# A change to a kernel

A Trainium2 kernel in Tile. Each change is traced through the code before it is run; then its result is given, and at the end why.

## The inputs

From the reference program:

~~~python
kernel_name = 'mk_adj_ffn_d1_adj_512_3b07e3'
def setup_inputs(seed: int = 0):
    np.random.seed(seed)
    _w = jnp.asarray
    def _rec_inputs():
        import jax
        import jax.numpy as jnp
        _gk = jax.random.key(seed)
        x = -0.0005207 + 1.001 * jax.random.normal(jax.random.fold_in(_gk, 1), (4096, 512), jnp.float32)
        _w = (1.0 + jnp.arange(4096, dtype=jnp.float32)) ** -0.5
        _w = _w / _w.mean()
        _pij = jnp.clip(0.00390625 * _w[:, None] * _w[None, :], 0.0, 1.0)
        _a = jax.random.uniform(jax.random.fold_in(_gk, 2), (4096, 4096)) < _pij
        _af = _a.astype(jnp.float32)
        adj = _af
        return x, adj
    x, adj = _rec_inputs()
    def _L0_gnn_setup():
        import jax, jax.numpy as jnp
        import numpy as np
        N = 4096
        INPUT_DIM = 512
        KEY_DIM = 64
        OUT_DIM = 512
        N_HEADS = 8
        IDENTITY_BIAS = 0.01
        MASK_VAL = 1e+16
        def _xavier(key, shape, gain=np.sqrt(2.0)):
            std = gain * np.sqrt(2.0 / (shape[-2] + shape[-1]))
            return jax.random.normal(key, shape, dtype=jnp.float32) * np.float32(std)
        key = jax.random.key(seed)
        kx, ka, kk, kq, kv, ko = jax.random.split(key, 6)
        node_matrix = jax.random.normal(kx, (N, INPUT_DIM), dtype=jnp.float32)
        adjacency_matrix = jax.random.bernoulli(ka, 0.01, (N, N)).astype(jnp.float32)
        Wks = _xavier(kk, (N_HEADS, INPUT_DIM, KEY_DIM))
        Wqs = _xavier(kq, (N_HEADS, INPUT_DIM, KEY_DIM))
        Wvs = _xavier(kv, (N_HEADS, INPUT_DIM, KEY_DIM))
        Wo = _xavier(ko, (N_HEADS, KEY_DIM, OUT_DIM))
        return {'node_matrix': node_matrix, 'adjacency_matrix': adjacency_matrix, 'Wks': Wks, 'Wqs': Wqs, 'Wvs': Wvs, 'Wo': Wo}
    _L0_gnn_all = _L0_gnn_setup()
    _L0_gnn_in = {k: v for k, v in _L0_gnn_all.items() if k in ('Wks', 'Wqs', 'Wvs', 'Wo', )}
    del _L0_gnn_all
    def _L0_ffn_setup():
        import jax, jax.numpy as jnp
        import numpy as np
        B, T, D = (4, 2048, 512)
        E, H, K = (8, 512, 2)
        key = jax.random.key(seed)
        ks = jax.random.split(key, 8)
        s_in = 1.0 / np.sqrt(D)
        s_h = 1.0 / np.sqrt(H)
        return {'x': jax.random.normal(ks[0], (B, T, D), dtype=jnp.float32), 'Wg': jax.random.uniform(ks[1], (D, E), jnp.float32, -s_in, s_in), 'bg': jax.random.uniform(ks[2], (E,), jnp.float32, -s_in, s_in), 'W1': jax.random.uniform(ks[3], (E, D, H), jnp.float32, -s_in, s_in), 'b1': jax.random.uniform(ks[4], (E, H), jnp.float32, -s_in, s_in), 'W2': jax.random.uniform(ks[5], (E, H, H), jnp.float32, -s_h, s_h), 'b2': jax.random.uniform(ks[6], (E, H), jnp.float32, -s_h, s_h)}
    _L0_ffn_all = _L0_ffn_setup()
    _L0_ffn_in = {k: v for k, v in _L0_ffn_all.items() if k in ('Wg', 'bg', 'W1', 'b1', 'W2', 'b2', )}
    del _L0_ffn_all
    return {
        "x": x,
        "adj": adj,
        "L0_gnn_Wks": _L0_gnn_in["Wks"],
        "L0_gnn_Wqs": _L0_gnn_in["Wqs"],
        "L0_gnn_Wvs": _L0_gnn_in["Wvs"],
        "L0_gnn_Wo": _L0_gnn_in["Wo"],
        "L0_ffn_Wg": _L0_ffn_in["Wg"],
        "L0_ffn_bg": _L0_ffn_in["bg"],
        "L0_ffn_W1": _L0_ffn_in["W1"],
        "L0_ffn_b1": _L0_ffn_in["b1"],
        "L0_ffn_W2": _L0_ffn_in["W2"],
        "L0_ffn_b2": _L0_ffn_in["b2"],
    }
~~~

## The kernel

This version passes the check below. Parts that the changes do not touch are left out, as marked.

~~~python
from contextlib import ExitStack
import concourse.bass as bass
import concourse.tile as tile
from concourse import mybir
from concourse.bass import ts
from concourse.masks import make_identity
from concourse._compat import with_exitstack
F32 = mybir.dt.float32
BF16 = mybir.dt.bfloat16
I32 = mybir.dt.int32
U16 = mybir.dt.uint16
F16 = mybir.dt.float16
AF = mybir.ActivationFunctionType
ALU = mybir.AluOpType
AX = mybir.AxisListType
PSUM = bass.MemoryType.PSUM
DRAM = bass.MemoryType.DRAM
P = 128
EPS = 1e-5
IDENTITY_BIAS = 0.01
# ... lines 21 to 29 stand in the diff
@with_exitstack
def kernel_body(
    ctx: ExitStack,
# ... lines 33 to 46 left out
):
    nc = tc.nc
    dram = ctx.enter_context(tc.tile_pool(name="dram", bufs=1, space=DRAM))
    flag_d = dram.tile([1, 1], I32, name="flag_d")
    fast(tc, dram, flag_d, x, adj, Wks, Wqs, Wvs, Wo, Wg, bg, W1, b1, W2, b2, out)
    with tc.tile_pool(name="flag", bufs=1) as fp:
        flag = fp.tile([1, 1], I32, name="flag")
        nc.sync.dma_start(out=flag, in_=flag_d)
        bad = nc.values_load(
            flag[:, 0:1], min_val=0, max_val=1,
            skip_runtime_bounds_check_because="a sum of comparisons, at most 1",
# ... lines 58 to 63 left out
def _fast(ctx, tc, dram, flag_d, x, adj, Wks, Wqs, Wvs, Wo, Wg, bg, W1, b1, W2, b2, out):
    nc = tc.nc
    N, D = x.shape
    H, _, KD = Wks.shape
    E, _, HID = W1.shape
    DC = D // P
    HC = HID // P
    NT = N // P
    TB = 512
    TPB = TB // P
    NP = H * KD // P
    HD = H * KD
# ... lines 76 to 82 stand in the diff
    NB = (2 * N + E * (P - 1)) // P
    W = D + 4
    ctx.enter_context(tc.manual_schedule())
    kv_d = dram.tile([N + 1, KVW], I32, name="kv_d")
    q_d = dram.tile([P, NP, N], F32, name="q_d")
    xs_d = dram.tile([E * R + P, W], F32, name="xs_d")
    const = ctx.enter_context(tc.tile_pool(name="const", bufs=1))
    ident = const.tile([P, P], F32, name="ident")
    make_identity(nc, ident)
    eye = const.tile([P, P], F32, name="eye")
    nc.vector.tensor_scalar_mul(eye, ident, float(EYE_GAIN))
    eps = const.tile([P, 1], F32, name="eps")
    nc.vector.memset(eps, EPS)
    bits = const.tile([P, NW, 16], U16, name="bits")
    for k in range(16):
        nc.vector.memset(bits[:, :, k], 1 << k)
    below = const.tile([P, P], BF16, name="below")
# ... lines 100 to 104 left out
    ones = const.tile([P, P], BF16, name="ones")
    nc.vector.memset(ones, 1.0)
    own_words = const.tile([P, NT, NW], U16, name="own_words")
    idx = []
    for g in range(NT // GL):
# ... lines 110 to 118 stand in the diff
    nc.vector.memset(count, 0.0)
    start_e = const.tile([P, E], F32, name="start_e")
    nc.gpsimd.iota(start_e, pattern=[[R, E]], base=0, channel_multiplier=0,
                   allow_small_or_imprecise_dtypes=True)
    before = const.tile([P, E, E], F32, name="before")
# ... lines 124 to 126 left out
    blank = const.tile([P, W], F32, name="blank")
    nc.vector.memset(blank, 0.0)
    nc.gpsimd.iota(blank[:, D : D + 1].bitcast(I32), pattern=[[0, 1]], base=N,
                   channel_multiplier=1)
    def places(g, ind, lp, psp, ptag):
        t0 = g * GL
        F = [P, GL, NT]
# ... lines 134 to 136 left out
        hold = {}
        def wide(a):
            return a.unsqueeze(2).to_broadcast(F)
# ... lines 140 to 181 left out
        def outer():
            rank, shift, base = hold["rank"], hold["shift"], hold["base"]
            place = lp.tile([P, GL, NT], F32, tag="place", name=f"place_{g}")
            part = lp.tile([P, GL, NT], F32, tag="part", name=f"part_{g}")
# ... lines 186 to 216 left out
    def group_lists(g, rp, ohp, psp, ptag):
        T = max(sum(ROOM[g * GL + t]) for t in range(GL))
        B2 = NT // 2
        hold = {"oh": {}}
# ... lines 221 to 242 left out
        def quads(b2):
            if b2 == 0:
                hold["ps"] = psp.tile([P, P], F32, tag=ptag, name=f"list_{g}")
            oh = hold["oh"].pop(b2)
            for k in range(2):
                for t in range(GL):
                    nc.tensor.matmul(
# ... lines 250 to 252 left out
                        skip_group_check=True,
                    )
        def copy():
            l = rp.tile([P, P], F32, tag="l", name=f"l_{g}")
            nc.scalar.copy(l, hold["ps"])
            hold["l"] = l
# ... lines 259 to 273 left out
    with ExitStack() as s1:
        adjp = s1.enter_context(tc.tile_pool(name="adj", bufs=7))
        wp = s1.enter_context(tc.tile_pool(name="wqkv", bufs=1))
        work = s1.enter_context(tc.tile_pool(name="p1", bufs=2))
        lp = s1.enter_context(tc.tile_pool(name="places", bufs=1))
        ohp = s1.enter_context(tc.tile_pool(name="oh", bufs=5))
        rp = s1.enter_context(tc.tile_pool(name="rr", bufs=1))
        ps_t = s1.enter_context(tc.tile_pool(name="ps1t", bufs=1, space=PSUM))
        ps_m = s1.enter_context(tc.tile_pool(name="ps1m", bufs=2, space=PSUM))
        ps_w = s1.enter_context(tc.tile_pool(name="ps1w", bufs=1, space=PSUM))
# ... lines 284 to 309 left out
        def stats(i):
            st = work.tile([P, nc.vector.BN_STATS_DIM], F32, tag="stats", name=f"st_{i}")
# ... lines 312 to 317 left out
        def norm(i):
            mv, rstd = mvs.pop(i)
            nc.vector.reciprocal(rstd, rstd)
            xns[i] = work.tile([P, D], F32, tag="xn", name=f"xn_{i}")
            nc.vector.tensor_scalar(
                xns[i], xts.pop(i), mv[:, 0:1], rstd, op0=ALU.subtract, op1=ALU.mult
            )
        turning = {}
        def turn_x(i, part):
            b, t = divmod(i, TPB)
            if part == 0:
                turning[i] = ps_t.tile([P, DC, P], F32, tag="pt", name=f"pt_{i}")
            pt = turning[i]
# ... lines 331 to 367 left out
        words = wp.tile([P, NT, NT, NW], U16, name="words")
        count2 = wp.tile([P, P, 2], F16, name="count2")
        nc.gpsimd.iota(count2, pattern=[[1, P], [0, 2]], base=0, channel_multiplier=0,
                       allow_small_or_imprecise_dtypes=True)
        val_f = wp.tile([P, GL, 2, NT // 2], F32, name="val_f")
        nc.gpsimd.iota(val_f, pattern=[[0, GL], [0, 2], [P, NT // 2]], base=1,
                       channel_multiplier=1, allow_small_or_imprecise_dtypes=True)
        val = wp.tile([P, GL * NT], F16, name="val")
# ... lines 376 to 384 left out
        for g in range(NT // GL):
            rm = lp.tile([P, GL, 3], F32, name=f"room{g}")
            for t in range(GL):
# ... lines 388 to 393 stand in the diff
        inds, wst = {}, {}
        def masks(h):
            a = ats.pop(h).bitcast(BF16)
# ... lines 397 to 402 left out
            wst[h] = work.tile([P, 512], F32, tag="ws", name=f"ws_{h}")
            nc.scalar.copy(wst[h], pwd)
        def turn_masks(h):
# ... lines 406 to 408 left out
            ws = wst.pop(h)
            pt = ps_w.tile([P, 4, GL, 32], F32, tag="wT", name=f"pwt_{h}")
            for m in range(4):
                nc.tensor.transpose(
                    pt[:, m].rearrange("p t w -> p (t w)"), ws[:, ts(m, P)], ident
                )
            b0 = 4 * c
            nc.scalar.copy(words[:, b0 : b0 + 4, g * GL : (g + 1) * GL, :], pt[:, :, :, :NW])
            nc.vector.tensor_single_scalar(
                inds[g][:, :, :, b0 : b0 + 4].rearrange("p t h b -> p b t h"),
                pt[:, :, :, NW : NW + 2], 0.0, op=ALU.is_gt,
            )
            if c == g:
# ... lines 422 to 425 left out
                nc.scalar.copy(
                    own_words[:, g * GL : (g + 1) * GL, :],
                    words.rearrange("p b i w -> p (b i) w")[
                        :, o0 : o0 + (GL - 1) * (NT + 1) + 1 : NT + 1, :
                    ],
                )
# ... lines 432 to 438 stand in the diff
                    ].bitcast(I32),
                )
        jobs = {}
        def job(n, f, *args):
            jobs.setdefault(n, []).append(lambda: f(*args))
        begins = [0]
        for i in range(NT):
            begins.append(begins[-1] + (2 * DC if i < TPB else 3 * DC))
            s = begins[i]
            if i + 1 < NT:
                job(s + 5, turn_x, i + 1, 0)
                job(s + 6, turn_x, i + 1, 1)
            if i + 2 < NT:
                job(s, stats, i + 2)
                job(s + 3, norm, i + 2)
                job(s + 4, load_x, i + 3)
        for h in range(NHC):
            s = 5 + 5 * h
            job(s, masks, h)
            job(s + 1, load_a, h + 7)
# ... lines 459 to 483 left out
        job(40, extras)
        slot = 0
        def step():
            nonlocal slot
            for f in jobs.pop(slot, []):
                f()
            slot += 1
        def project_q(b, p):
            pq = ps_m.tile([P, TB], F32, tag="mm", name=f"pq_{b}_{p}")
            for c in range(DC):
                step()
                nc.tensor.matmul(
                    pq, w["q"][:, c, ts(p, P)], xTs[b][:, c, :],
                    start=(c == 0), stop=(c == DC - 1),
                )
            qT = work.tile([P, TB], F32, tag="qT", bufs=3, name=f"qT_{b}_{p}")
            nc.scalar.mul(qT, pq, KD ** -0.5)
# ... lines 501 to 507 stand in the diff
                    step()
                    nc.tensor.matmul(
# ... lines 510 to 518 stand in the diff
        for p in range(NP):
            project_q(NT // TPB - 1, p)
        while jobs:
            step()
    tail = ctx.enter_context(tc.tile_pool(name="tail", bufs=1, side="right"))
    wff = ctx.enter_context(tc.tile_pool(name="wff", bufs=1, side="right"))
    w1 = wff.tile([P, E, DC, HID], F32, name="w1")
# ... lines 526 to 580 stand in the diff
            nc.sync.dma_start(out=qs[i], in_=q_d[:, :, ts(i, P)])
        def load_xi(i):
            xs_[i] = mid.tile([P, W], F32, tag="x", bufs=8, name=f"x_{i}")
# ... lines 584 to 681 stand in the diff
        group_of = {i: g for g, m in enumerate(groups) for i in m}
        gst = {}
# ... lines 684 to 690 stand in the diff
            taken.update(n + k for k in range(length))
# ... lines 692 to 730 stand in the diff
                g = group_of[i]
                m = groups[g]
                xi = xs_[i][:, :D]
                nc.vector.tensor_add(xi, xi, hold["py"])
                nc.sync.dma_start(out=out[ts(i, P), :], in_=xi)
                if g not in gst:
                    gst[g] = small.tile([P, 2, 4], F32, tag="mvg", name=f"mvg_{g}")
                k = m.index(i)
# ... lines 739 to 754 stand in the diff
            hold = {}
            def root():
                mv = gst[g]
                var = small.tile([P, 4], F32, tag="var", name=f"var_{g}")
                nc.vector.tensor_scalar_add(var[:, :G], mv[:, 1, :G], EPS)
                half = small.tile([P, 4], I32, tag="half", name=f"half_{g}")
                nc.vector.tensor_single_scalar(
                    half[:, :G], var[:, :G].bitcast(I32), 1, op=ALU.logical_shift_right
                )
                y = small.tile([P, 4], F32, tag="root", name=f"root_{g}")
                nc.vector.tensor_scalar(
                    y[:, :G].bitcast(I32), half[:, :G], -1.0, float(RSQRT_MAGIC),
                    op0=ALU.mult, op1=ALU.add,
                )
                nc.vector.tensor_scalar_mul(var[:, :G], var[:, :G], -0.5)
                for k in range(3):
                    t = small.tile([P, 4], F32, tag="rt", name=f"rt_{g}_{k}")
# ... lines 772 to 782 left out
            def norm(k):
                xi = xs_[m[k]]
                nc.scalar.activation(
                    xi[:, :D], xi[:, :D], AF.Identity, bias=hold["shift"][:, k : k + 1],
                    scale=hold["y"][:, k : k + 1],
                )
                nc.gpsimd.iota(xi[:, D : D + 1].bitcast(I32), pattern=[[0, 1]],
                               base=m[k] * P, channel_multiplier=1)
            def flip(k):
                i = m[k]
                pt = ps_m.tile([P, DC, P], F32, tag="m", name=f"px_{i}")
# ... lines 794 to 809 left out
            def rank():
                l = hold["l"][:, :G]
                F = [P, G, E, E]
                own = l.unsqueeze(3).to_broadcast(F)
# ... lines 814 to 816 left out
                same = small.tile([P, 4, E, E], F32, tag="same", bufs=1, name=f"same_{g}")[:, :G]
# ... lines 818 to 822 left out
            def place():
# ... lines 824 to 826 left out
                upto = small_tile("upto", [5, E], BF16)
# ... lines 828 to 832 left out
            def number_places():
                chosen, upto = hold["chosen"], hold["upto"]
# ... lines 835 to 849 left out
                    hold["slot"] = small.tile(
                        [P, 2, 4], I32, tag="slot_i", bufs=3, name=f"slot_i_{g}"
                    )
# ... lines 853 to 860 left out
                nc.vector.tensor_copy(hold["slot"][:, j, :G], slot[:, j, :G])
# ... lines 862 to 867 left out
            def finish():
# ... lines 869 to 872 left out
                nc.vector.reciprocal(w2_[:, 0, :G], more[:, :G])
# ... lines 874 to 879 left out
            def scatter(k, j):
                nc.gpsimd.memset(tick, 0.0)
                s = nc.gpsimd.indirect_dma_start(
                    out=xs_d,
                    out_offset=bass.IndirectOffsetOnAxis(
                        ap=hold["slot"][:, j, k : k + 1], axis=0
                    ),
                    in_=xs_[m[k]], in_offset=None,
                )
                for t in scatters:
                    tc.declare_no_dep(s.ins, t.ins, reason="other rows")
                scatters.append(s)
            at(n, root)
            n += 1
            last = n
            for k in range(G):
                at(n, lambda k=k: norm(k))
                f = reserve(n + 1, 1)
                at(f, lambda k=k: flip(k))
                last = reserve(f + 2, 1)
                at(last, lambda k=k: gate(k))
                n = last
            n = last + 1
            at(n, rank)
            at(n + 1, place)
            n = reserve(n + 2, 2)
            at(n, number_places)
            at(n + 1, keep_places)
            at(n + 2, lambda: pick(0))
            at(n + 3, lambda: pick(1))
            at(n + 4, weigh)
            at(n + 5, finish)
            n += 6
            for k in range(G):
# ... lines 914 to 920 stand in the diff
            out=wo, in_=Wo.rearrange("h k o -> (h k) o").rearrange("(c p) o -> p c o", p=P)
        )
        S = len(steps)
        issued = 0
        def issue(upto):
            nonlocal issued
            while issued < min(upto, S):
                st = steps[issued]
                if st["k"] == 0:
                    if st["i"] == 0:
# ... lines 931 to 937 stand in the diff
            nonlocal turned
            while turned < min(S, n + 1):
# ... lines 940 to 952 stand in the diff
                    i = steps[n]["i"]
                    load_xi(i)
                    if 2 <= i < 2 + E:
                        nc.sync.dma_start(
                            out=w1[:, i - 2], in_=W1[i - 2].rearrange("(c p) f -> p c f", p=P)
# ... lines 958 to 968 stand in the diff
                w2 = w2p.tile([P, E, HC, D], F32, name="w2")
                for e in range(E):
                    nc.scalar.dma_start(
                        out=w2[:, e], in_=W2[e].rearrange("(c p) f -> p c f", p=P)
                    )
            n += 1
        pn = ps_m.tile([P, E], F32, tag="m", name="pn")
# ... lines 976 to 989 stand in the diff
        nc.vector.tensor_max(badb, fine[:, 1:2], fine[:, 0:1])
        pb = ps_m.tile([P, 1], F32, tag="m", name="pb")
        nc.tensor.matmul(pb, ones, badb, start=True, stop=True)
        bad_i = tail.tile([1, 1], I32, name="bad_i")
        nc.vector.tensor_single_scalar(bad_i, pb[:1], 0.5, op=ALU.is_gt)
        nc.sync.dma_start(out=flag_d, in_=bad_i)
        full = tail.tile([P, NT], F32, name="full")
        nc.gpsimd.iota(full, pattern=[[P, NT]], base=0, channel_multiplier=0,
                       allow_small_or_imprecise_dtypes=True)
        more = tail.tile([P, E, NT], F32, name="more")
        nc.vector.tensor_tensor(
            more, number.unsqueeze(2).to_broadcast([P, E, NT]),
            full.unsqueeze(1).to_broadcast([P, E, NT]), op=ALU.is_gt,
        )
        tiles_e = tail.tile([P, E], F32, name="tiles_e")
        nc.vector.tensor_reduce(tiles_e, more, axis=AX.X, op=ALU.add)
        none = tail.tile([P, E], F32, name="none")
        nc.vector.memset(none, 0.0)
        upto = tail.tile([P, E], F32, name="upto_e")
        nc.vector.tensor_tensor_scan(
            upto, tiles_e, none, initial=0.0, op0=ALU.add, op1=ALU.add
# ... lines 1011 to 1020 left out
        nc.vector.tensor_reduce(expert, past, axis=AX.X, op=ALU.add)
        nc.vector.tensor_mul(past, past, tiles_e.unsqueeze(1).to_broadcast([P, NB, E]))
        first = tail.tile([P, NB], F32, name="first")
        nc.vector.tensor_reduce(first, past, axis=AX.X, op=ALU.add)
# ... lines 1025 to 1042 left out
    for e in range(E):
        last = nc.values_load(
# ... lines 1045 to 1051 left out
    with ExitStack() as s4:
        work = s4.enter_context(tc.tile_pool(name="p4", bufs=2))
        bbp = s4.enter_context(tc.tile_pool(name="bb", bufs=1, side="right"))
        ps_x = s4.enter_context(tc.tile_pool(name="ps_x", bufs=2, space=PSUM))
        ps_h = s4.enter_context(tc.tile_pool(name="ps_h", bufs=2, space=PSUM))
        ps_t = s4.enter_context(tc.tile_pool(name="ps_t", bufs=2, space=PSUM))
        ps_y = s4.enter_context(tc.tile_pool(name="ps_y", bufs=2, space=PSUM))
        bb = bbp.tile([P, 2, E, D], F32, name="bb")
        for k, b_ in enumerate((b1, b2)):
# ... lines 1061 to 1073 left out
        def turn(b):
            pt = ps_x.tile([P, DC, P], F32, tag="x", name=f"pt_e{b}")
# ... lines 1076 to 1095 left out
        def turn_hidden(b):
            pt = ps_t.tile([P, HC, P], F32, tag="t", name=f"pht_{b}")
# ... lines 1098 to 1102 left out
        def second(b):
            py = ps_y.tile([P, D], F32, tag="y", name=f"py_e{b}")
# ... lines 1105 to 1139 left out
def general(ctx, tc, x, adj, Wks, Wqs, Wvs, Wo, Wg, bg, W1, b1, W2, b2, out):
    nc = tc.nc
    N, D = x.shape
    H, _, KD = Wks.shape
    E, _, HID = W1.shape
    DC = D // P
    HC = HID // P
    NT = N // P
    TB = 512
    NTB = N // TB
    TPB = TB // P
    NP = H * KD // P
    QW = 1024
    NQ = N // QW
    GT = 4
    NG = NT // GT
    const = ctx.enter_context(tc.tile_pool(name="const", bufs=1))
    dram = ctx.enter_context(tc.tile_pool(name="dram", bufs=1, space=DRAM))
    ident = const.tile([P, P], F32, name="ident")
# ... lines 1159 to 1177 left out
    def transposed(psum, dst, src, name):
        pt = psum.tile([P, DC, P], F32, tag="pt", name=f"pt_{name}")
# ... lines 1180 to 1182 left out
    with tc.tile_pool(name="kv", bufs=1) as kv:
        kT = kv.tile([P, NP, N], F32, name="kT")
        v = kv.tile([P, NT, H * KD], F32, name="v")
        with tc.tile_pool(name="wqkv", bufs=1) as wp, tc.tile_pool(
            name="p1", bufs=3
        ) as work, tc.tile_pool(name="p1b", bufs=2) as block, tc.tile_pool(
            name="ps1t", bufs=2, space=PSUM
        ) as ps_t, tc.tile_pool(name="ps1", bufs=4, space=PSUM) as ps:
# ... lines 1191 to 1198 left out
            for b in range(NTB):
# ... lines 1200 to 1207 left out
                for p in range(NP):
                    pk = ps.tile([P, TB], F32, tag="mm", name=f"pk_{b}_{p}")
# ... lines 1210 to 1231 left out
        with tc.tile_pool(name="wo", bufs=1) as wop, tc.tile_pool(
            name="adj", bufs=NQ + 1
        ) as adjp, tc.tile_pool(name="sc", bufs=2 * NQ) as scp, tc.tile_pool(
            name="pT", bufs=3
        ) as pTp, tc.tile_pool(name="p2", bufs=2) as work, tc.tile_pool(
            name="p2o", bufs=1
        ) as single, tc.tile_pool(name="small", bufs=3) as small, tc.tile_pool(
            name="ps_s", bufs=2, space=PSUM
        ) as ps_s, tc.tile_pool(name="ps_t", bufs=2, space=PSUM) as ps_t, tc.tile_pool(
            name="ps_o", bufs=1, space=PSUM
        ) as ps_o, tc.tile_pool(name="ps_e", bufs=1, space=PSUM) as ps_e:
            wo = wop.tile([P, NP, D], F32, name="wo")
# ... lines 1244 to 1266 left out
            def scores(i, h):
                pr, r0 = divmod(h * KD, P)
                if h == 0:
                    rinv[i] = work.tile([P, H], F32, tag="rinv", name=f"rinv_{i}")
                s, top = [], None
                for j in range(NQ):
                    pss = ps_s.tile([P, QW], F32, tag="s", name=f"ps_{i}_{h}_{j}")
                    for m in range(QW // 512):
                        nc.tensor.matmul(
                            pss[:, ts(m, 512)],
                            q_in[i][r0 : r0 + KD, pr, :],
                            kT[r0 : r0 + KD, pr, j * QW + m * 512 : j * QW + (m + 1) * 512],
                            start=True, stop=True,
                        )
                    sj = scp.tile([P, QW], F32, tag="s", name=f"s_{i}_{h}_{j}")
                    new = small.tile([P, 1], F32, tag=f"top{j}", name=f"top_{i}_{h}_{j}")
                    nc.vector.tensor_tensor_reduce(
                        out=sj, in0=pss, in1=bias[i][j], scale=1.0,
                        scalar=-3.0e38 if top is None else top,
                        op0=ALU.add, op1=ALU.max, accum_out=new,
                    )
                    top = new
                    s.append(sj)
                neg = small.tile([P, 1], F32, tag="neg", name=f"neg_{i}_{h}")
                nc.vector.tensor_scalar_mul(neg, top, -1.0)
                sums = small.tile([P, NQ], F32, tag="sums", name=f"sums_{i}_{h}")
                for j in range(NQ):
                    nc.scalar.activation(
                        s[j], s[j], AF.Exp, bias=neg, accum_out=sums[:, j : j + 1]
                    )
                total = small.tile([P, 1], F32, tag="total", name=f"total_{i}_{h}")
                nc.vector.reduce_sum(total, sums, axis=AX.X)
                nc.vector.reciprocal(rinv[i][:, h : h + 1], total)
                return s
# ... lines 1301 to 1330 left out
            def project(i, o):
                xt = x_in.pop(i)
                pt = ps_e.tile([P, NP, P], F32, tag="e", name=f"poT_{i}")
                for c in range(NP):
                    nc.tensor.transpose(pt[:, c, :], o[:, ts(c, P)], ident)
                oT = single.tile([P, NP, P], F32, tag="oT", name=f"oT_{i}")
                nc.scalar.copy(oT, pt)
                py = ps_e.tile([P, D], F32, tag="e", name=f"py_{i}")
                for c in range(NP):
                    nc.tensor.matmul(
                        py, oT[:, c, :], wo[:, c, :], start=(c == 0), stop=(c == NP - 1)
                    )
                nc.vector.tensor_add(xt, xt, py)
                nc.gpsimd.dma_start(out=out[ts(i, P), :], in_=xt)
# ... lines 1345 to 1364 left out
    with tc.tile_pool(name="wffn", bufs=1) as wp, tc.tile_pool(name="route", bufs=1) as rp:
# ... lines 1366 to 1385 left out
        before = rp.tile([P, E, E], F32, name="before")
# ... lines 1387 to 1398 left out
        with tc.tile_pool(name="p3", bufs=3) as work, tc.tile_pool(
            name="p3s", bufs=3
        ) as small, tc.tile_pool(name="ps3t", bufs=2, space=PSUM) as ps_t, tc.tile_pool(
            name="ps3", bufs=2, space=PSUM
        ) as ps, tc.tile_pool(name="ps3p", bufs=2, space=PSUM) as ps_p:
# ... lines 1404 to 1425 left out
                same = small.tile([P, E, E], F32, tag="same", name=f"same_{i}")
# ... lines 1427 to 1440 left out
                slot = small.tile([P, 2], F32, tag="slot", name=f"slot_{i}")
# ... lines 1442 to 1475 left out
            full = rp.tile([P, NT], F32, name="full")
# ... lines 1477 to 1487 left out
            upto = rp.tile([P, E], F32, name="upto")
# ... lines 1489 to 1527 left out
        with tc.tile_pool(name="p4", bufs=2) as work, tc.tile_pool(
            name="ps_x", bufs=2, space=PSUM
        ) as ps_x, tc.tile_pool(name="ps_h", bufs=2, space=PSUM) as ps_h, tc.tile_pool(
            name="ps_t", bufs=2, space=PSUM
        ) as ps_t, tc.tile_pool(name="ps_y", bufs=2, space=PSUM) as ps_y:
# ... lines 1533 to 1624 left out
    for i, (shape, dtype) in enumerate(_OUTS):
# ... lines 1626 to 1631 left out
~~~

## The check

Each version is built for the chip and then run in the instruction-level simulator with its race detector on. The run must end, and the outputs must be finite and agree with the reference within bounds. A version can fail by a data race, a semaphore race, a deadlock, NaN or inf, wrong values, a read of memory that it has not written, or a refusal by the build. The simulator fills memory that was never written with NaN and refuses most reads of bytes that still belong to an earlier tile. Tile gives a tile its slot at its first write; tiles of one tag take their slots in the order in which the code first writes them, while other ready work may be reordered; a deadlock over slots is found when the kernel is built. The race detector takes semaphore waits and drains, with what follows from them, as order. Queue order serves between TensorE's matmuls and transposes, except in the row-tile case below; on another engine it does not order a compute instruction's write after an earlier compute instruction's read, whatever the distance. It also counts as data races, when nothing orders them, two engines on one PSUM bank and 32-partition quadrant, reads included; two matmuls from different row tiles of one tiling mode into one bank and quadrant; and two Pool instructions in which different Q7 cores both read or both write the same 16 partitions, the cores being counted from each operand's start partition. A wait on an engine's compute instruction covers its earlier compute instructions. Most reads of SBUF or PSUM bytes last written under another tensor's name are refused, padding included.

## Change 1, to the kernel above

~~~diff
--- before.py
+++ after.py
@@ -21,9 +21,9 @@
 MASK_VAL = 1e16
 RSQRT_MAGIC = 0x5F3759DF
 ROOM = [
-    (11, 14, 3), (7, 7, 6), (7, 5, 6), (6, 4, 6), (5, 4, 6), (6, 3, 5), (5, 3, 5), (5, 3, 5),
-    (4, 3, 5), (5, 2, 5), (4, 3, 4), (4, 3, 4), (4, 2, 5), (4, 2, 4), (4, 2, 4), (4, 2, 4),
-    (4, 2, 4), (3, 3, 3), (3, 3, 3), (4, 2, 3), (3, 2, 4), (3, 2, 4), (3, 2, 4), (3, 2, 4),
+    (3, 22, 3), (6, 8, 6), (6, 6, 6), (6, 4, 6), (5, 5, 5), (5, 4, 5), (5, 3, 5), (5, 3, 5),
+    (4, 4, 4), (5, 2, 5), (4, 3, 4), (4, 3, 4), (4, 3, 4), (4, 2, 4), (4, 2, 4), (4, 2, 4),
+    (4, 2, 4), (3, 3, 3), (3, 3, 3), (3, 3, 3), (3, 3, 3), (3, 3, 3), (3, 3, 3), (3, 3, 3),
 ] + [(3, 2, 3)] * 8
 SUM_MIN, SUM_MAX = 1e-20, 1e30
 EYE_GAIN = 1.010050167084168057
@@ -76,7 +76,9 @@
     NW = P // 16
     GL = 4
     CW = 32
-    KVW = 2 * HD + NT * NW // 2
+    VW = KD + 1
+    HV = HD + H * VW
+    KVW = HV + NT * NW // 2
     BIG = 4096.0
     HALF = P // 2
     R = N + P
@@ -110,9 +112,7 @@
         longest = max(sum(ROOM[g * GL + t]) for t in range(GL))
         idx.append(const.tile([P, GL, longest], I32, name=f"idx{g}"))
     over = const.tile([P, NT], F32, name="over")
-    ones_f = const.tile([P, HALF], F32, name="ones_f")
-    nc.vector.memset(ones_f, 1.0)
-    inverses = const.tile([2 * NT, NP * P], F32, name="inverses")
+    inverses = const.tile([P, NT, H], F32, name="inverses")
     wg = const.tile([P, DC, E], F32, name="wg")
     bg_sb = const.tile([P, E], F32, name="bg_sb")
     count = const.tile([P, E], BF16, name="count")
@@ -388,6 +388,9 @@
                 for c in range(3):
                     nc.gpsimd.memset(rm[:, t, c : c + 1], float(P * ROOM[g * GL + t][c]))
             rooms.append(rm)
+        kvrs = [wp.tile([P, HV], F32, name=f"kvr{k}") for k in range(2)]
+        for t in kvrs:
+            nc.gpsimd.memset(t[:, HD:].rearrange("p (h v) -> p h v", v=VW)[:, :, KD:], 1.0)
         zero = wp.tile([1, KVW], I32, name="zero")
         nc.gpsimd.memset(zero, 0)
         nc.gpsimd.dma_start(out=kv_d[0:1, :], in_=zero)
@@ -432,7 +435,7 @@
             if c == NH - 1 and g % 4 == 3:
                 h0 = g // 4 * (NT // 2)
                 nc.scalar.dma_start(
-                    out=kv_d[1:, 2 * HD + h0 * NW // 2 : 2 * HD + (h0 + NT // 2) * NW // 2]
+                    out=kv_d[1:, HV + h0 * NW // 2 : HV + (h0 + NT // 2) * NW // 2]
                     .rearrange("(b p) w -> p b w", p=P),
                     in_=words.rearrange("p b i w -> p b (i w)")[
                         :, :, h0 * NW : (h0 + NT // 2) * NW
@@ -501,7 +504,7 @@
             nc.scalar.dma_start(out=q_d[:, p, ts(b, TB)], in_=qT)
         for i in range(NT):
             b, t = divmod(i, TPB)
-            kvr = work.tile([P, 2 * HD], F32, tag="kvr", name=f"kvr_{i}")
+            kvr = kvrs[i % 2]
             for k, n in enumerate(("k", "v")):
                 pk = ps_m.tile([P, HD], F32, tag="mm", name=f"p{n}_{i}")
                 for c in range(DC):
@@ -510,9 +513,15 @@
                         pk, xTs[b][:, c, ts(t, P)], w[n][:, c, :],
                         start=(c == 0), stop=(c == DC - 1),
                     )
-                nc.scalar.copy(kvr[:, ts(k, HD)], pk)
+                if n == "k":
+                    nc.scalar.copy(kvr[:, :HD], pk)
+                else:
+                    nc.scalar.copy(
+                        kvr[:, HD:].rearrange("p (h v) -> p h v", v=VW)[:, :, :KD],
+                        pk.rearrange("p (h v) -> p h v", v=KD),
+                    )
             nc.scalar.dma_start(
-                out=kv_d[1 + i * P : 1 + (i + 1) * P, : 2 * HD], in_=kvr.bitcast(I32)
+                out=kv_d[1 + i * P : 1 + (i + 1) * P, :HV], in_=kvr.bitcast(I32)
             )
             if b > 0:
                 project_q(b - 1, t)
@@ -526,55 +535,49 @@
     xs_ = {}
     scatters = []
     with ExitStack() as s2:
-        ps_m = s2.enter_context(tc.tile_pool(name="ps_m", bufs=1, space=PSUM))
+        ps_m = s2.enter_context(tc.tile_pool(name="ps_m", bufs=2, space=PSUM))
         ps_o = s2.enter_context(tc.tile_pool(name="ps_o", bufs=1, space=PSUM))
         small = s2.enter_context(tc.tile_pool(name="small", bufs=3, side="right"))
         mid = s2.enter_context(tc.tile_pool(name="mid", bufs=1, side="right"))
         s3 = ExitStack()
-        ps_s = s3.enter_context(tc.tile_pool(name="ps_s", bufs=2, space=PSUM))
-        ps_k = s3.enter_context(tc.tile_pool(name="ps_k", bufs=2, space=PSUM))
-        kvp = s3.enter_context(tc.tile_pool(name="kvp", bufs=9))
+        ps_s = s3.enter_context(tc.tile_pool(name="ps_s", bufs=1, space=PSUM))
+        ps_k = s3.enter_context(tc.tile_pool(name="ps_k", bufs=1, space=PSUM))
+        kvp = s3.enter_context(tc.tile_pool(name="kvp", bufs=13))
         step = s3.enter_context(tc.tile_pool(name="step", bufs=4))
         qp = s3.enter_context(tc.tile_pool(name="qp", bufs=1))
         steps = []
         for i in range(NT):
             ta, tm, tb = ROOM[i]
-            halves = []
-            a_ = [("a", k) for k in range(ta)]
-            b_ = [("b", ta + tm + k) for k in range(tb)]
-            while a_ or b_:
-                if a_:
-                    halves.append(a_.pop(0))
-                if b_:
-                    halves.append(b_.pop(0))
-            order = [("own", None), ("mid", ta)]
-            for k in range(1, tm + 1):
-                upto = len(halves) * k // tm
-                order += halves[len(halves) * (k - 1) // tm : upto]
+            order = [("own", ())]
+            for k in range(max(tm, ta)):
                 if k < tm:
-                    order.append(("mid", ta + k))
+                    order.append(("both", (ta + k,)))
+                if k < ta:
+                    order.append(("split", (k, ta + tm + k)))
             for k, (kind, at) in enumerate(order):
-                steps.append(dict(i=i, kind=kind, at=at, k=k, last=k == len(order) - 1))
+                steps.append(dict(i=i, kind=kind, at=at, k=k, last=k == len(order) - 1,
+                                  kv=[], wv=[], kT=[]))
         later = {}
         def at(n, job):
             later.setdefault(n, []).append(job)
-        def gather(s):
+        def gather(s, x):
             st = steps[s]
-            g = kvp.tile([P, KVW], I32, tag="kv", name=f"kv_{s}")
+            g = kvp.tile([P, KVW], I32, tag="kv", name=f"kv_{s}_{x}")
             i = st["i"]
             if st["kind"] == "own":
                 nc.sync.dma_start(
-                    out=g[:, : 2 * HD], in_=kv_d[1 + i * P : 1 + (i + 1) * P, : 2 * HD]
+                    out=g[:, :HV], in_=kv_d[1 + i * P : 1 + (i + 1) * P, :HV]
                 )
             else:
+                a = st["at"][x]
                 nc.gpsimd.indirect_dma_start(
                     out=g, out_offset=None, in_=kv_d,
                     in_offset=bass.IndirectOffsetOnAxis(
-                        ap=idx[i // GL][:, i % GL, st["at"] : st["at"] + 1], axis=0
+                        ap=idx[i // GL][:, i % GL, a : a + 1], axis=0
                     ),
                 )
-            st["kv"] = g.bitcast(F32)
-            st["wv"] = g[:, 2 * HD :].bitcast(U16)
+            st["kv"].append(g.bitcast(F32))
+            st["wv"].append(g[:, HV:].bitcast(U16))
         qs = {}
         def load_q(i):
             qs[i] = qp.tile([P, NP, P], F32, tag="q", bufs=3, name=f"q_{i}")
@@ -584,98 +587,89 @@
             nc.sync.dma_start(out=xs_[i][:, :D], in_=x[ts(i, P), :])
         def turn(s):
             st = steps[s]
-            g, i = st["kv"], st["i"]
-            pk = ps_k.tile([P, NP, P], F32, tag="k", name=f"pkT_{s}")
-            for p in range(NP):
-                nc.tensor.transpose(pk[:, p, :], g[:, ts(p, P)], ident)
-            kT = step.tile([P, NP, P], F32, tag="kT", name=f"kT_{s}")
-            nc.scalar.copy(kT, pk)
-            st["kT"] = kT
+            i = st["i"]
+            nk = len(st["kv"])
+            pk = ps_k.tile([P, 2, 2, NP, HALF], F32, tag="k", name=f"pkT_{s}")
+            for x, g in enumerate(st["kv"]):
+                for p in range(NP):
+                    for c in range(2):
+                        for r in range(2):
+                            nc.tensor.matmul(
+                                pk[r * KD : (r + 1) * KD, c, x, p, :],
+                                g[c * HALF : (c + 1) * HALF, p * P + r * KD : p * P + (r + 1) * KD],
+                                ident[c * HALF : (c + 1) * HALF, c * HALF : (c + 1) * HALF],
+                                start=True, stop=True,
+                            )
+            kT = step.tile([P, 2, 2, NP, HALF], F32, tag="kT", bufs=3, name=f"kT_{s}")
+            nc.scalar.copy(
+                kT[:, :, :nk].rearrange("p c x j k -> p c (x j k)"),
+                pk[:, :, :nk].rearrange("p c x j k -> p c (x j k)"),
+            )
+            st["kT"] = [kT[:, :, x] for x in range(nk)]
+            t = step.tile([P, NW, 16], U16, tag="t", bufs=6, name=f"t_{s}")
             if st["kind"] == "own":
-                wv, bv = own_words[:, i, :], bits
+                words = [own_words[:, i, :]]
             else:
-                wv = st["wv"][:, i * NW : (i + 1) * NW]
-                bv = bits
-                if st["kind"] == "a":
-                    wv, bv = wv[:, : NW // 2], bits[:, : NW // 2]
-                elif st["kind"] == "b":
-                    wv, bv = wv[:, NW // 2 :], bits[:, NW // 2 :]
-            nw = bv.shape[1]
-            t = step.tile([P, NW, 16], U16, tag="t", bufs=6, name=f"t_{s}")
-            nc.vector.tensor_tensor(
-                t[:, :nw], wv.unsqueeze(2).to_broadcast([P, nw, 16]), bv, op=ALU.bitwise_and
-            )
-            st["t"] = t[:, :nw].rearrange("p w k -> p (w k)")
+                words = [wv[:, i * NW : (i + 1) * NW] for wv in st["wv"]]
+            nw = NW // len(words)
+            for x, wv in enumerate(words):
+                w = slice(x * nw, (x + 1) * nw)
+                nc.vector.tensor_tensor(
+                    t[:, w], wv[:, w].unsqueeze(2).to_broadcast([P, nw, 16]), bits[:, w],
+                    op=ALU.bitwise_and,
+                )
+            st["t"] = t.rearrange("p w k -> p (w k)")
             if st["kind"] == "own":
                 m = step.tile([P, P], F32, tag="m", bufs=2, name=f"m_{s}")
                 nc.vector.scalar_tensor_tensor(
                     m, st["t"], 0.0, eye, op0=ALU.is_gt, op1=ALU.max
                 )
                 st["m"] = m
-        accs, os_ = {}, {}
+        os_ = {}
         def scores(s):
             st = steps[s]
-            i, kind = st["i"], st["kind"]
-            q, kT = qs[i], st["kT"]
-            full = kind in ("own", "mid")
-            nq = P if full else HALF
-            h0 = HALF if kind == "b" else 0
+            q, parts = qs[st["i"]], st["kT"]
+            nq = P // len(parts)
             ps = ps_s.tile([P, 2, HD], F32, tag="s", name=f"ps_{s}")
-            for p in range(NP):
-                for r in range(2):
-                    for c in range(2):
-                        nc.tensor.matmul(
-                            ps[c * HALF : (c + 1) * HALF, r, p * nq : (p + 1) * nq],
-                            kT[r * KD : (r + 1) * KD, p, c * HALF : (c + 1) * HALF],
-                            q[r * KD : (r + 1) * KD, p, h0 : h0 + nq],
-                            start=True, stop=True,
-                        )
-            pr = step.tile([P, H, P], F32, tag="pr", bufs=6, name=f"pr_{s}")
-            shape = [P, H, nq]
-            if full:
-                p3 = pr
-                nc.scalar.activation(
-                    pr.rearrange("p h q -> p (h q)"), ps.rearrange("p r f -> p (r f)"), AF.Exp
-                )
-            else:
-                p3 = pr.rearrange("p h q -> p (h q)")[:, :HD].rearrange("p (h q) -> p h q", q=nq)
-                nc.scalar.activation(
-                    p3.rearrange("p (r a) q -> p r (a q)", r=2), ps[:, :, : HD // 2], AF.Exp
-                )
-            if kind == "own":
-                nc.vector.tensor_mul(p3, p3, st["m"].unsqueeze(1).to_broadcast(shape))
+            for x, kT in enumerate(parts):
+                for p in range(NP):
+                    for r in range(2):
+                        for c in range(2):
+                            nc.tensor.matmul(
+                                ps[c * HALF : (c + 1) * HALF, r,
+                                   p * P + x * nq : p * P + (x + 1) * nq],
+                                kT[r * KD : (r + 1) * KD, c, p, :],
+                                q[r * KD : (r + 1) * KD, p, x * nq : (x + 1) * nq],
+                                start=True, stop=True,
+                            )
+            pr = step.tile([P, H, P], F32, tag="pr", bufs=3, name=f"pr_{s}")
+            nc.scalar.activation(
+                pr.rearrange("p h q -> p (h q)"), ps.rearrange("p r f -> p (r f)"), AF.Exp
+            )
+            if st["kind"] == "own":
+                nc.vector.tensor_mul(pr, pr, st["m"].unsqueeze(1).to_broadcast([P, H, P]))
             else:
                 nc.vector.scalar_tensor_tensor(
-                    p3, st["t"].unsqueeze(1).to_broadcast(shape), 0.0, p3,
+                    pr, st["t"].unsqueeze(1).to_broadcast([P, H, P]), 0.0, pr,
                     op0=ALU.is_gt, op1=ALU.mult,
                 )
-            st["pr"] = p3
-            if kind == "own":
-                accs[i] = mid.tile([P, H, P], F32, tag="acc", bufs=2, name=f"acc_{i}")
-                return
-            acc = accs[i]
-            if st["k"] == 1:
-                nc.vector.tensor_add(acc, p3, steps[s - 1]["pr"])
-            else:
-                part = acc[:, :, h0 : h0 + nq]
-                nc.vector.tensor_add(part, part, p3)
+            st["pr"] = pr
         def values(s):
             st = steps[s]
-            i, kind = st["i"], st["kind"]
-            full = kind in ("own", "mid")
-            if kind == "own":
-                os_[i] = ps_o.tile([P, NP, P], F32, tag="o", name=f"o_{i}")
-            o, g, p3 = os_[i], st["kv"], st["pr"]
-            nq = P if full else HALF
-            h0 = HALF if kind == "b" else 0
+            i = st["i"]
+            if st["k"] == 0:
+                os_[i] = ps_o.tile([P, 2, 512], F32, tag="o", name=f"o_{i}")
+            o, kv, pr = os_[i], st["kv"], st["pr"]
             for h in range(H):
                 p, hd = divmod(h, 2)
-                nc.tensor.matmul(
-                    o[hd * KD : (hd + 1) * KD, p, h0 : h0 + nq],
-                    g[:, HD + h * KD : HD + (h + 1) * KD], p3[:, hd * NP + p, :],
-                    start=(kind == "own" and p == 0), stop=st["last"],
-                    skip_group_check=True,
-                )
+                for c in range(2):
+                    nc.tensor.matmul(
+                        o[c * HALF : (c + 1) * HALF, h // NP, (h % NP) * VW : (h % NP + 1) * VW],
+                        pr[:, hd * NP + p, c * HALF : (c + 1) * HALF],
+                        kv[c % len(kv)][:, HD + h * VW : HD + (h + 1) * VW],
+                        start=(st["k"] == 0 and h % NP == 0), stop=st["last"],
+                        skip_group_check=True,
+                    )
         groups = [list(range(g, g + 4)) for g in range(0, NT - 4, 4)] + [
             [NT - 4, NT - 3], [NT - 2], [NT - 1]
         ]
@@ -684,7 +678,7 @@
         ends = [n for n, st in enumerate(steps) if st["last"]]
         taken = set()
         for n in ends:
-            taken.update((n, n + 1, n + 3, n + 4, n + 5))
+            taken.update((n + 1, n + 2, n + 3, n + 4))
         def reserve(n, length):
             while any(n + k in taken for k in range(length)):
                 n += 1
@@ -692,39 +686,28 @@
             return n
         def end_of(i, n):
             hold = {}
-            def copy_o():
-                o = mid.tile([P, NP, P], F32, tag="osb", name=f"osb_{i}")
-                nc.scalar.copy(o, os_[i])
-                hold["o"] = o
-            def add_up():
-                ps = ps_m.tile([P, NP * P], F32, tag="m", name=f"sums_{i}")
-                for r in range(2):
-                    nc.tensor.matmul(
-                        ps[r * KD : (r + 1) * KD, :], ones_f,
-                        accs[i][:, r * NP : (r + 1) * NP, :].rearrange("p h q -> p (h q)"),
-                        start=True, stop=True,
-                    )
-                hold["sums"] = ps
-            def invert():
-                r = mid.tile([P, NP * P], F32, tag="rb", bufs=1, name=f"rb_{i}")
-                nc.vector.reciprocal(r, hold["sums"])
-                hold["r"] = r
             def scale():
-                on, r = hold["o"], hold["r"]
+                o = os_[i][:, :, : NP * VW].rearrange("p b (h v) -> p b h v", v=VW)
+                r = inverses[:, i].rearrange("p (b h) -> p b h", b=2)
+                nc.vector.reciprocal(r, o[:, :, :, KD])
+                on = mid.tile([P, 2, NP, KD], F32, tag="on", name=f"on_{i}")
                 nc.vector.tensor_mul(
-                    on.rearrange("p c q -> p (c q)"), on.rearrange("p c q -> p (c q)"), r
-                )
-                hold["on"] = on
-                for k in range(2):
-                    nc.sync.dma_start(
-                        out=inverses[2 * i + k : 2 * i + k + 1, :], in_=r[k * KD : k * KD + 1, :]
-                    )
+                    on, o[:, :, :, :KD], r.unsqueeze(3).to_broadcast([P, 2, NP, KD])
+                )
+                hold["on"] = on.rearrange("p b h v -> p (b h v)")
+            def flip_o():
+                pt = ps_m.tile([P, NP, P], F32, tag="m", name=f"po_{i}")
+                for c in range(NP):
+                    nc.tensor.transpose(pt[:, c, :], hold["on"][:, ts(c, P)], ident)
+                oT = mid.tile([P, NP, P], F32, tag="oT", name=f"oT_{i}")
+                nc.scalar.copy(oT, pt)
+                hold["oT"] = oT
             def project(c0):
                 if c0 == 0:
                     hold["py"] = ps_m.tile([P, D], F32, tag="m", name=f"py_{i}")
                 for c in range(c0, c0 + 2):
                     nc.tensor.matmul(
-                        hold["py"], hold["on"][:, c, :], wo[:, c, :],
+                        hold["py"], hold["oT"][:, c, :], wo[:, c, :],
                         start=(c == 0), stop=(c == NP - 1),
                     )
             def residual():
@@ -739,16 +722,14 @@
                 stats = small.tile([P, nc.vector.BN_STATS_DIM], F32, tag="stats", name=f"sb_{i}")
                 nc.vector.bn_stats(stats, xi)
                 nc.vector.bn_aggr(gst[g][:, :, k], stats)
-            copy_o()
-            add_up()
-            at(n + 1, invert)
-            at(n + 2, scale)
-            at(n + 3, lambda: project(0))
-            at(n + 4, lambda: project(2))
-            at(n + 5, residual)
+            scale()
+            at(n + 1, flip_o)
+            at(n + 2, lambda: project(0))
+            at(n + 3, lambda: project(2))
+            at(n + 4, residual)
             g = group_of[i]
             if i == groups[g][-1]:
-                route(g, n + 6)
+                route(g, n + 5)
         def route(g, n):
             m = groups[g]
             G = len(m)
@@ -914,7 +895,7 @@
                 for j in range(2):
                     at(n, lambda k=k, j=j: scatter(k, j))
                     n += 1
-        AHEAD = 8
+        AHEAD = 7
         tick = small.tile([1, 1], F32, bufs=1, name="tick")
         wo = mid.tile([P, NP, D], F32, name="wo")
         nc.scalar.dma_start(
@@ -931,7 +912,8 @@
                         load_q(0)
                     if st["i"] + 1 < NT:
                         load_q(st["i"] + 1)
-                gather(issued)
+                for x in range(max(1, len(st["at"]))):
+                    gather(issued, x)
                 issued += 1
         turned = 0
         def turn_upto(n):
@@ -940,13 +922,16 @@
                 turn(turned)
                 turned += 1
         issue(AHEAD)
-        turn_upto(4)
-        for n in range(3):
+        turn_upto(3)
+        for n in range(2):
             scores(n)
         n = 0
         while n < S or any(k >= n for k in later):
-            if n + 3 < S:
-                scores(n + 3)
+            if n + 2 < S:
+                scores(n + 2)
+            turn_upto(n + 4)
+            for job in later.pop(n, []):
+                job()
             if n < S:
                 values(n)
                 if n + 3 < S and steps[n + 3]["last"]:
@@ -958,11 +943,7 @@
                         )
                 if steps[n]["last"]:
                     end_of(steps[n]["i"], n)
-            for job in later.pop(n, []):
-                job()
-            if n < S:
                 issue(n + 1 + AHEAD)
-                turn_upto(n + 5)
             if n == S:
                 s3.close()
                 w2p = ctx.enter_context(tc.tile_pool(name="w2p", bufs=1))
@@ -976,14 +957,14 @@
         nc.tensor.matmul(pn, ones, count, start=True, stop=True)
         number = tail.tile([P, E], F32, name="number")
         nc.vector.tensor_copy(number, pn)
-        fl = tail.tile([2 * NT, NP * P], F32, name="fl")
-        nc.vector.tensor_single_scalar(fl, inverses, 1.0 / SUM_MAX, op=ALU.is_ge)
+        inv = inverses.rearrange("p i h -> p (i h)")
+        fl = tail.tile([P, NT * H], F32, name="fl")
+        nc.vector.tensor_single_scalar(fl, inv, 1.0 / SUM_MAX, op=ALU.is_ge)
         nc.vector.scalar_tensor_tensor(
-            fl, inverses, 1.0 / SUM_MIN, fl, op0=ALU.is_le, op1=ALU.mult
+            fl, inv, 1.0 / SUM_MIN, fl, op0=ALU.is_le, op1=ALU.mult
         )
         fine = tail.tile([P, 2], F32, name="fine")
-        nc.vector.memset(fine, 1.0)
-        nc.vector.tensor_reduce(fine[: 2 * NT, 0:1], fl, axis=AX.X, op=ALU.min)
+        nc.vector.tensor_reduce(fine[:, 0:1], fl, axis=AX.X, op=ALU.min)
         nc.vector.tensor_reduce(fine[:, 1:2], over, axis=AX.X, op=ALU.max)
         badb = tail.tile([P, 1], BF16, name="badb")
         nc.vector.tensor_single_scalar(fine[:, 0:1], fine[:, 0:1], 0.5, op=ALU.is_lt)
~~~

### Trace

1. The hunks, in order.
 - ROOM: new (a, mid, b) counts.
 - VW=65, HV=512+8·65=1032, KVW=1032+128=1160.
 - `ones_f` goes. `inverses` becomes [P, 32, 8].
 - Two persistent `kvrs` tiles carry ones columns. `words` go to column HV of `kv_d`.
 - The V copy is strided.
 - PSUM: `ps_m` 2 bufs, `ps_s` and `ps_k` 1 each. `kvp` 13 bufs.
 - Steps become own/both/split, and a split gathers two tiles.
 - `turn`, `scores` and `values` are rewritten, and `os_` is [P, 2, 512].
 - `taken` is n+1..n+4. `end_of` becomes scale, flip_o, project, residual. `route` starts at n+5.
 - AHEAD is 7, and later jobs run before `values`.
 - The flag arithmetic runs on `inverses`.

2. PSUM space. Tag m takes 1 bank × 2. `o` is 2·512 fp32, 2 banks. `s` is 2 banks. `k` is 2·2·4·64 = 1024 fp32, 2 banks. The sum is 8, which fits exactly.

3. Do row tiles share a bank? In `turn`, the operands start at partition c·64 (row tile c), and the output `pk[..., c, x, p, :]` has 512 fp32 per c, so row tile c owns bank c. In `scores`, row tile r writes bank r of `ps`. In `values` all 128 rows are used. The row tiles stay apart.

4. Accumulation in `o`. `start=(st["k"] == 0 and h % NP == 0)` fires at h=0 (bank 0) and h=4 (bank 1), once for each c, on partitions 0-63 and 64-127. The Trainium skill on PSUM says that the flag clears the bits of the whole bank on the quadrants written, so heads 1-3 find clear bits and overwrite. Columns reach 4·65=260, below 512. Correct.

5. Who writes the ones? `nc.gpsimd.memset(t[:, HD:]...[:, :, KD:], 1.0)` covers column 64 of each 65 under the same tile name. The ACT copies write only `:KD`, so the ones survive reuse. The DMA sends `:HV`, and the words fill HV to 1160. Row 0 is zeroed over KVW. The own gather fills `:HV`, and `values` reads no further. No unwritten byte is read.

6. List indices. A split uses k and ta+tm+k with k<ta, so it needs ta == tb. Every new ROOM triple has that, (3,22,3) and (3,2,3) included. The largest sum stays 28. How excess a-only keys are placed lies in left-out lines; `over` feeds the flag that selects the general path.

7. kv slots. At `issue(n+1+AHEAD)` steps n+1..n+7 are live. The densest window of (6,4,6) is s b s b s s s: 7+5=12 tiles, and (5,2,5) also gives 12. Thirteen slots suffice. `kT` with 3 bufs: at iteration n, `scores(n+2)` precedes `turn(n+3)`, so few are live. `pr` is live for n, n+1, n+2, which is 3. These close.

8. SBUF growth in phase 2. kvp grows by 60320−41472=18848 B, kT by 4096, `pr` falls by 12288, `acc` by 8192, const by about 1280. The net of these is about 1.2 KB. The total cannot be formed from the printed lines.

9. `x` slots: `xs_[i] = mid.tile(..., tag="x", bufs=8)`. The load is emitted at the step three before the end of tile i (`steps[n + 3]["last"]`). The last use is `scatter(k, j)`, which reads `xs_[m[k]]`. Do loads still follow the scatters that free their slots? Steps per tile are now 1+tm+ta: tiles 8-11 take 9, 8, 8, 8; tile 12 takes 8; tiles 13-16 take 7; from 24 on, 6. Formerly the last tiles took 9.

10. Group 2 (tiles 8..11), with E the last step of tile 11. The next ends are E+8, E+15, E+22, E+29 and E+36 (tile 16). Each end blocks the four steps after it. Then `route(g, n + 5)`:
 - root at E+5, norm 0 at E+6.
 - flip 0 at E+7; gate 0 from E+9, where 9-12 are taken, so E+13.
 - flip 1 at E+14; gate 1 from 16 to E+20.
 - flip 2 at E+21; gate 2 from 23 to E+27.
 - flip 3 at E+28; gate 3 from 30 to E+34.
 - rank E+35, place E+36; `reserve(n + 2, 2)` from 37 gives E+41 and E+42; finish E+46.
 - the scatters of x_8 are at E+47 and E+48.
 Reservations by an earlier group can only make this later.

11. `load_xi(16)` comes at E+36−3 = E+33. The eight slots then hold x_8..x_15, and x_8 is first released after E+48. So x_16's first write is emitted about 15 iterations before the read that frees its slot. Group 1 by contrast scatters x_4 at E'+36 and E'+37 and loads x_12 at E'+38, which just closes. In the old code the 9-step tiles loaded at +42 against scatters at +39 and +40.

12. Can the wait be met anyway? The load sits on the SP queue. Later on that queue is the own gather of tile 18, whose own step is E+44; it is issued at iteration E+37 by `issue(n+1+7)`. At iteration E+40, `turn_upto(n + 4)` puts `turn(E+44)` on TensorE, which needs that gather. `number_places` at E+41 puts its matmuls behind that turn, and the scatters of x_8 need its slot numbers. The cycle is: load of x_16 → scatter of x_8 → number_places → turn(E+44) → own gather of tile 18 → load of x_16. Could reordering break it? `tc.manual_schedule()` is entered, so the emitted order is taken as the order of each queue. The cycle holds.

13. Remaining places. The job keys set by `end_of` start at n+1, so none is lost by popping before `values`. `scale` reads `o` before the next tile's `values`, so one `o` slot works. `fine` is now wholly written by its two reductions.

14. Weighing. Banks, accumulation, ones columns and kv slots close. The shorter tiles leave too few free steps for routing, so the eight x slots run out at tile 16 with a circular wait. It does not depend on data or timing and should show when the kernel is built. The forecast is a deadlock over the slots of tag `x`; the SBUF total is a lesser risk.

Verdict before the run: it deadlocks (chance of passing: 12 in 100).

### Result

The version deadlocked.

~~~text
DeadlockException: Deadlock detected!
Tile x_16_18708 (needed by I-18709, InstDMACopy from kernel.py::587) is waiting for a slot of tag 'x' of pool 'mid' (bufs=8); all of that tag's slots are held by x_10_14806, x_11_15501, x_12_16233, x_13_16863, x_14_17478, x_15_18093, x_8_13399, x_9_14121.
If the tiles on a line above must be live at the same time, raise bufs= for their tag or give some of them another tag.
  line 1609, in kernel: with _tile.TileContext(nc) as tc:
~~~

## Trying a fix

Steps 10 to 12 found this. The message's `x_16` is step 11's load, waiting on slots of tag `x` (bufs=8) held by `x_8` to `x_15`. With `ps_m` at two buffers, one covers `po`/`py` and one covers routing, so blocking steps after every end is needless.

~~~diff
--- before.py
+++ after.py
@@ -678,6 +678,4 @@
         ends = [n for n, st in enumerate(steps) if st["last"]]
         taken = set()
-        for n in ends:
-            taken.update((n + 1, n + 2, n + 3, n + 4))
         def reserve(n, length):
             while any(n + k in taken for k in range(length)):
@@ -730,5 +728,5 @@
             g = group_of[i]
             if i == groups[g][-1]:
-                route(g, n + 5)
+                route(g, n + 4)
         def route(g, n):
             m = groups[g]
~~~

Root runs after `residual` at E+4. Four gates end at E+17, `number_places` is at E+20, and x_a is scattered at E+26 and E+27. Even six-step tiles load x_(a+8) only at E+27, after that iteration's jobs. Routing tiles still reserve steps against each other, so tag `m` needs two slots. The risks are left-out job bodies, the unprinted SBUF total and a fault hidden by the deadlock. Chance of passing: 72 in 100.

The patched version passed the check.

The run confirms that freeing the four blocked steps and starting `route` at `n + 4` together end the deadlock; the patched version was not run on a chip. It cures the fault, adds no order and keeps all that the change set out to do except its `taken` line and the `n + 5` at which it starts `route`. No slot of tag `m` is set apart for `po`/`py` or for routing, as the try put it: both kinds rotate through the same two slots, and that two suffice without the blocked steps rests on the run, since several job bodies are left out. It gives up the spacing that kept routing matmuls out of the projection steps. Neither hunk was tested alone: without the second, `x_a`'s last scatter is at E+28, one iteration after a six-step tile's load at E+27, and whether a circular wait would then close is not shown. Raising `bufs=` of `x` is another place, if SBUF allows.

## Why change 1 failed

Each rotating tile must have its last read emitted so that the read does not wait, through the queues, on the load that reuses its slot. The rule comes from emission order under `manual_schedule`, and the message agrees with it. Before the change, the 9-step tiles gave the routing enough free steps to scatter before the load.

A likely shorter closing edge: the VectorE residual of tile 16 (E+40) needs its `x` tile and stands ahead of `keep_places` (E+42), whose slot numbers the scatter of `x_8` needs.

On a chip. The build stops while the instructions are being ordered, so no program exists and nothing reaches a chip.

The trace in hindsight. The forecast was right, and steps 9 to 11 decided it. Step 7 is false in "`scores(n+2)` precedes `turn(n+3)`": `while turned < min(S, n + 1)` under `turn_upto(n + 4)` turns step n+4, as step 12 has it, and four turns precede `scores(0)`. Step 12 gave one likely path and missed the shorter one through the VectorE residual; the message confirms neither. Steps 6 and 8 were left open on lines left out; the patched version keeps ROOM and the pools, so its pass settles both for this check. The trace named no second fault.

To carry over. When a change shortens the loop that later jobs are scheduled into, recompute for every group the step of the last read of each rotating tile against the step of the load that reuses its slot. Where the read is emitted after the load, follow the queues to see whether the read waits on that load.
